# A change to a kernel

A Trainium2 kernel in raw Bass. Each change is traced through the code before it is run; then its result is given, and at the end why.

## The inputs

From the reference program:

~~~python
kernel_name = 'mk_seq_preln_d2_jaxref_r4_7e42b8'
~~~

The reference program's inputs, by name, type and shape:

~~~text
L0_attn_x: float32 [8, 1024, 256]
L0_attn_w_qkv: float32 [256, 768]
L0_attn_w_out: float32 [256, 256]
L0_ffn_proj: float32 [256, 16]
L0_ffn_C1: float32 [16, 128]
L0_ffn_Win1: float32 [257, 128]
L0_ffn_Wout1: float32 [1024, 128]
L0_ffn_C2: float32 [16, 128]
L0_ffn_Win2: float32 [1025, 128]
L0_ffn_Wout2: float32 [256, 128]
L1_attn_Wq_down: float32 [256, 1024]
L1_attn_Wk_down: float32 [256, 1024]
L1_attn_Wv_down: float32 [256, 1024]
L1_attn_Wq_up_c: float32 [64, 8]
L1_attn_Wq_up_e: float32 [64, 8]
L1_attn_Wk_up_c: float32 [64, 8]
L1_attn_Wk_up_e: float32 [64, 8]
L1_attn_Wv_up: float32 [64, 16]
L1_attn_Wc: float32 [256, 256]
L1_ffn_Ws1: float32 [256, 128]
L1_ffn_Ws2: float32 [128, 256]
L1_ffn_W1: float32 [8, 256, 128]
L1_ffn_W2: float32 [8, 128, 256]
L1_ffn_Wr: float32 [256, 8]
~~~

## The kernel

This version passes the check below. Parts that the changes do not touch are left out, as marked.

~~~python
import concourse.bass as bass
from concourse import mybir
from concourse.alu_op_type import AluOpType as ALU
from contextlib import ExitStack
F32 = mybir.dt.float32
BF16 = mybir.dt.bfloat16
ACT = mybir.ActivationFunctionType
AX = mybir.AxisListType
P = 128
BANK = 512
LN_EPS = 1e-5
NEG = -1.0e30
LOWEST = -3.0e38
B, T, D = 8, 1024, 256
H = 16
DH = D // H
TT = T // P
KD = D // P
NC = T // BANK
TPC = TT // NC
L = 64
E0, R, O = 16, 128, 1024
OC = O // P
NE, FE = 8, 128
# ... lines 25 to 45 left out
SETUP_COPIES = (11, 10)
PACK_S, PACK_T = True, True
BANKS = (0, 1, 2, 3, 4, 6, 7)
SETUP_BANKS = 5
# ... lines 50 to 55 stand in the diff
    return max(P * j, BANK * c), BANK * (c + 1)
def key_tiles(c):
    return range(TPC * (c + 1))
def attention_passes():
# ... lines 60 to 75 left out
def normalisation(n, b, c):
    return [([("rstd", n, b, c)], "+xn"), ([("norm", n, b, c, 0)], ""), ([("norm", n, b, c, 1)], ""),
            ([("xt", n, b, c, 0)], ""), ([("xt", n, b, c, 1)], "-xn")]
def projection(b, l, c):
    steps = normalisation(2 * l, b, c)
    for m in range(2):
        for w in range(2):
            steps += [([("qk_", b, l, c, m, w)], "" if m or w else "+scratch"), ([("qk", b, l, c, m, w)], "")]
    old = values_before(b, l, c)
    if old:
        steps.append(("after", ("pv", UNIT[old[0], old[1], NG - 1, old[2]], TT - 1)))
    for tp in range(TPC // 2):
        steps += [([("v_", b, l, c, tp)], ""), ([("v", b, l, c, tp)], "")]
    return steps + [("after", ("p2", b, l, c, 1, 0)), ("after", ("p2", b, l, c, 1, 1)), ([], "-scratch")]
def splits(b, l, c, w):
    steps = []
    for m in range(2):
        steps.append(("after", ("qk", b, l, c, m, w)))
        steps += [([(kind, b, l, c, m, w)], "") for kind in (("rot", "add", "p0") if l else ()) + ("rest", "p1", "p2")]
    return steps
def attended(b, l, c):
    steps = [([("yt", b, l, c, 0)], ""), ([("yt", b, l, c, 1)], "")]
    for tp in range(TPC // 2):
        steps += [([("ao_", b, l, c, tp)], ""), ([("ao", b, l, c, tp)], "")]
# ... lines 100 to 109 stand in the diff
    for tp in range(TPC // 2):
        steps.append(([("fo", b, c, tp)], "-scratch" if tp else ""))
# ... lines 112 to 118 stand in the diff
    before = [("after", ("out", n // NC, n % NC))] if n >= 0 else []
    return before + [([("load", b, c)], ""), ([("stat", b, c)], "")]
TIMES = {
    "most": (0.0, ("DVE", 0.19)), "mx": (0.0, ("POOL", 1.15)),
    "load": (0.0, ("SP", 6.0)), "stat": (0.0, ("DVE", 2.2)), "rstd": (0.0, ("POOL", 1.35)), "norm": (0.0, ("ACT", 0.8)),
    "xt": (0.44, ("ACT", 0.6)), "yt": (0.44, ("ACT", 0.6)), "qk_": (0.86,), "qk": (0.86, ("ACT", 0.9)),
# ... lines 125 to 141 stand in the diff
            for p, width in score_parts(i) for h in range(0, HG, packed(width))]
def packed(width):
    return {P: 4, 2 * P: 2}.get(width, 1) if PACK_S else 1
# ... lines 145 to 150 left out
def windows():
    out = [([], [], loaded(0, 0) + loaded(0, 1) + projection(0, 0, 0)), ([(0, 0, 0)], [], projection(0, 0, 1))]
    for b in range(B):
        more = b + 1 < B
        ahead = loaded(b + 1, 0) + projection(b + 1, 0, 0) if more else []
        second = (loaded(b + 1, 1) + projection(b + 1, 0, 1) if more else []) + [("after", ("fo", b, 1, 1))] + projection(b, 1, 1)
        first = [("after", ("fo", b, 0, 1))] + projection(b, 1, 0)
        if b:
            out.append(([(b, 0, 1)], attended(b, 0, 0) + attended(b - 1, 1, 0) + first_ffn(b, 0) + second_ffn(b - 1, 0), []))
            out.append(([(b - 1, 1, 1)], attended(b, 0, 1) + first_ffn(b, 1), first + ahead))
            out.append(([(b, 1, 0)] + ([(b + 1, 0, 0)] if more else []), attended(b - 1, 1, 1) + second_ffn(b - 1, 1), second))
        else:
            out.append(([(0, 0, 1)], attended(0, 0, 0) + first_ffn(0, 0), ahead + first))
            out.append(([(0, 1, 0), (1, 0, 0)], attended(0, 0, 1) + first_ffn(0, 1), second))
    out.append(([(B - 1, 1, 1)], attended(B - 1, 1, 0) + second_ffn(B - 1, 0), []))
    out.append(([], attended(B - 1, 1, 1) + second_ffn(B - 1, 1), []))
    return out
class Plan:
    def __init__(self):
        self.order, self.at = [], {}
        self.pe, self.busy = 0.0, {"ACT": 0.0, "DVE": 0.0, "POOL": 0.0, "SP": 0.0}
        self.chains, self.ready, self.locks = [[] for _ in range(5)], [0.0] * 5, {}
        self.free, self.used, self.place = [0.0 if b >= SETUP_BANKS else NEVER for b in BANKS], [0] * len(BANKS), {}
        self.ring, self.st, self.stepped, self.steps, self.pvs, self.held = [], [], 0, {}, [], []
        self.parts, self.rows, self.out, self.moving = {}, {}, {}, 0.0
        self.s_unit, self.s_items, self.waiting, self.outputs, self.s_first, self.loads = 0, score_items(0), [], [], {}, {}
        self.done, self.open, self.next_load = {}, [0, 0], 0
    def put(self, item, end):
        self.order.append(item)
        self.at[item] = end
# ... lines 181 to 202 left out
        for item in step[0]:
# ... lines 204 to 218 left out
    def give(self, n):
        items, lock = self.chains[n].pop(0)
        through = self.ready[n]
        start = self.ready[n]
        spent = 0.0
        for item in items:
# ... lines 225 to 246 left out
            if item[0] == "mx":
                self.waiting.append((item[1], time + MARGIN))
# ... lines 249 to 282 left out
    def score(self):
        item = self.s_items.pop(0)
        u, i, h, p = item[1:]
        width = dict(score_parts(i))[p]
# ... lines 287 to 327 left out
        self.steps[u, j] = end
# ... lines 329 to 342 left out
        if any(item not in self.at for item in values):
# ... lines 344 to 383 left out
def program_order():
# ... lines 385 to 402 left out
    while main or todo or any(plan.chains) or plan.held or plan.outputs:
# ... lines 404 to 444 left out
        if plan.waiting:
            choices.append((max(plan.waiting[0][1], plan.ring_time()), RANK['mt'], plan.max_rows, ()))
        if plan.outputs and plan.may_normalise(plan.outputs[0][0]):
            choices.append((max(plan.outputs[0][1], plan.ring_time()), RANK['nm'], plan.normalise, ()))
        for n in range(2, 5):
            if plan.head(n):
                choices.append((plan.chain_time(n), 9, "wait", ()))
        if plan.may_load(plan.next_load):
            choices.append((max(plan.parts[key] for key in needed(plan.next_load)), 9, "wait", ()))
        for n in range(2):
            time = plan.chain_time(n)
            if time is not None and not takes_time(plan.head(n)):
                choices.append((time, 9, "wait", ()))
# ... lines 458 to 510 left out
    for item in ORDER:
        if item[0] in kinds:
# ... lines 513 to 528 left out
for _kind, *_key in ORDER:
# ... lines 530 to 533 left out
    elif _kind == "fo" and _key[2] == TPC // 2 - 1:
        VAR[2, _key[0], _key[1]] = len(VAR)
ENT = ordinals("epow")
MT = ordinals("mt")
MOST = ordinals("most")
KEEP = ordinals("keep")
UP = ordinals("up")
# ... lines 541 to 549 left out
def turned_slot(key):
    return 1 if key[0] == "xt" and key[1] in (0, 2) else 0
def plan_transposed():
    before, kept, readers, last = {}, {}, {}, {}
    for item in ORDER:
        kind = item[0]
        if kind in ("xt", "yt") and item[4] == 0:
            key = item[:4]
            old = last.get(turned_slot(key))
            if old:
                before[key], kept[key] = readers[old], old
# ... lines 561 to 569 stand in the diff
    return before, kept
T_BEFORE, T_KEPT = plan_transposed()
def x_slot(b, c):
    return (NC * b + c) % X_SLOTS
# ... lines 574 to 577 left out
def transformer_kernel(nc, x_d, w_qkv_d, w_out_d, proj_d, c1_d, win1_d, wout1_d, c2_d, win2_d, wout2_d,
                       wqd_d, wkd_d, wvd_d, wquc_d, wque_d, wkuc_d, wkue_d, wvu_d, wc_d,
                       ws1_d, ws2_d, w1_d, w2_d, wr_d, cos_d, sin_d, kidx_d, out_d):
    ctx = ExitStack()
    with ctx:
        def sb(name, shape, dt=F32):
            return ctx.enter_context(nc.sbuf_tensor(name, shape, dt))
# ... lines 585 to 587 left out
        turned = sb("turned", [P, 2, KD, BANK])
        scratch = sb("scratch", [P, 8, BANK])
# ... lines 590 to 606 left out
        shift = sb("shift", [P, 4 * NC, TPC])
        minus = sb("minus", [P, 4 * NC, TPC])
        neg_half = sb("neg_half", [P, TPC])
# ... lines 610 to 624 stand in the diff
        sin = sb("sin", [P, T])
        ident = sb("ident", [P, P])
        ident_b = sb("ident_b", [P, P], BF16)
        mask_b = sb("mask_b", [P, BANK], BF16)
        kidx = sb("kidx", [P, 2, E0])
# ... lines 630 to 638 stand in the diff
        flag = sb("flag", [1, 1])
        flag_i = sb("flag_i", [1, 1], mybir.dt.int32)
# ... lines 641 to 647 stand in the diff
        z2 = scratch[:, 7]
        flat = probs[:].rearrange("p a h t -> p (a h t)")
        down = flat[:, 0:3 * KD * H * L].rearrange("p (w k n) -> p w k n", w=3, k=KD)
        dT = flat[:, 3 * KD * H * L:].rearrange("p (i d) -> p i d", d=D)
        early = scratch[:, 4:8].rearrange("p a n -> p (a n)")
        wo1_s = early[:, 0:O].rearrange("p (o r) -> p o r", r=R)
        wo2_s = early[:, O:O + KD * R].rearrange("p (o r) -> p o r", r=R)
        up = early[:, O + KD * R:O + KD * R + 3 * 2 * DH].rearrange("p (w n) -> p w n", w=3)
# ... lines 656 to 659 left out
        kept_d = nc.dram_tensor("kept", [B, NC, P, KD, BANK], F32)
# ... lines 661 to 701 left out
        a_ready = sem("a_ready")
# ... lines 703 to 710 left out
        dve_chain = sem("dve_chain")
# ... lines 712 to 720 left out
        def written(eng, key):
            b, n = PLACE[key]
            eng.wait_ge(full[b], n + 1)
        def arrived(eng, key):
            written(eng, key)
            return t_bank[PLACE[key][0]]
        def read_out(key):
            return drained[PLACE[key][0]]
        def in_sbuf(eng, key):
            b, n = PLACE[key]
            eng.wait_ge(drained[b], n + 1)
# ... lines 732 to 742 left out
        def _(sp):
# ... lines 744 to 763 left out
            def load_stack(u):
# ... lines 765 to 768 left out
                if u >= NBUF:
                    written(sp, last_transposed(u - NBUF, key_tiles(UNITS[u - NBUF][3])[-1]))
                loaded, i, n = stk_loaded[u % NBUF], u % NBUF, BANK * (c + 1)
                heads = slice(HG * g, HG * (g + 1))
                q = q_d[b][l][heads, :, :, BANK * c:BANK * (c + 1)]
                for r in range(2):
                    rows = slice(ROWS_T * r, ROWS_T * (r + 1))
# ... lines 776 to 781 left out
            def load_max(u):
                in_sbuf(sp, ("mt", u))
                sp.dma_start(stk_q[ROWS_S:ROWS, u % NBUF], mT[:]).then_inc(m_loaded, 16)
            def keep(b, c):
                for kd in range(KD):
                    in_sbuf(sp, ("xt", 3, b, c, kd))
                sp.dma_start(kept_d[b, c], turned[:, turned_slot(("xt", 3))]).then_inc(kept, 16)
            def store_x(b, c):
                in_sbuf(sp, ("down", b, c, 1))
# ... lines 791 to 794 left out
            for w, d in enumerate((wqd_d, wkd_d, wvd_d)):
                sp.dma_start(down[:, w], d.rearrange("(k p) n -> p k n", p=P)).then_inc(fold_loaded, 16)
# ... lines 797 to 800 left out
            for odd in range(2):
                part = up[L * odd:L * (odd + 1), :, DH * odd:DH * (odd + 1)]
                sp.dma_start(part[:, 0, 0:hd], wquc_d).then_inc(fold_loaded, 16)
                sp.dma_start(part[:, 0, hd:DH], wque_d).then_inc(fold_loaded, 16)
                sp.dma_start(part[:, 1, 0:hd], wkuc_d).then_inc(fold_loaded, 16)
                sp.dma_start(part[:, 1, hd:DH], wkue_d).then_inc(fold_loaded, 16)
# ... lines 807 to 820 stand in the diff
            assert len(weights) == WEIGHT_LOADS
            late = [weights]
            def load_weights():
                for dst, src in late[0]:
                    sp.dma_start(dst, src).then_inc(w_loaded, 16)
            for kind, *key in ORDER:
# ... lines 827 to 837 left out
                elif kind == "keep":
                    keep(*key)
# ... lines 840 to 847 left out
            with sp.If(routed > 0):
# ... lines 849 to 851 left out
                for n in range(NC * B):
# ... lines 853 to 855 left out
                    sp.wait_ge(g_add, NE * (n + 1))
# ... lines 857 to 859 left out
        def _(pe):
            def claim(key):
                b, n = PLACE[key]
                if n:
                    pe.wait_ge(drained[b], n)
                return t_bank[b], full[b]
            def tile(key):
                b = PLACE[key][0]
                return t_bank[b], full[b]
            def xT(n, b, c, kd):
                return turned[:, turned_slot(("xt", n)), kd, :]
            def need_xT(n, b, c):
                for kd in range(KD):
                    in_sbuf(pe, ("xt", n, b, c, kd))
# ... lines 874 to 905 left out
            def score(u, i, h, p):
                c, slot = UNITS[u][3], u % NBUF
                width = dict(score_parts(i))[p]
# ... lines 909 to 926 left out
            def scores_t(u, j, h):
# ... lines 928 to 932 left out
                cols, width = slice(a - BANK * c, z - BANK * c), z - a
                for k in range(packed_t(j, c)):
                    ins = pe.matmul(out[:, width * k:width * (k + 1)], stk_k[0:ROWS, slot, h + k, P * j:P * (j + 1)],
                                    stk_q[0:ROWS, slot, h + k, cols], start=True, stop=True)
                ins.then_inc(done, 1)
            def weigh_values(u, j):
# ... lines 939 to 941 left out
                else:
                    in_sbuf(pe, last_transposed(u, j))
                if j == 0 and u:
                    pe.wait_ge(o_drained, u)
                if g == 0 and j % TPC == 0:
                    for tp in range(TPC // 2):
                        in_sbuf(pe, ("v", b, l, j // TPC, tp))
                a, z = query_range(j, c)
                cols, v = slice(a - BANK * c, z - BANK * c), v_slot(b, l, j // TPC)
# ... lines 951 to 954 left out
            def normalise(u):
                out, done = claim(("nm", u))
                pe.wait_ge(o_drained, u + 1)
                for i in range(TPC):
                    ins = pe.transpose(out[:, P * i:P * (i + 1)], oT[:, u % 2, P * i:P * (i + 1)], ident[:])
                ins.then_inc(done, 1)
            def transposed_y(b, l, c, kd):
                in_sbuf(pe, ("nm", LAST_UNIT[b, l, c]))
                pt, done = claim(("yt", b, l, c, kd))
                for i in range(TPC):
                    ins = pe.transpose(pt[:, P * i:P * (i + 1)], y[:, PASS[b, l, c] % 2, i, P * kd:P * (kd + 1)], ident[:])
                ins.then_inc(done, 1)
            def project_y(i, b, l, c, tp):
                key = ("ao", b, l, c, tp)
                if i == 0:
                    for kd in range(KD):
                        in_sbuf(pe, ("yt", b, l, c, kd))
                    claim(key)
                pt, done = tile(key)
                yT = turned[:, turned_slot(("yt", b))]
# ... lines 975 to 1001 stand in the diff
                    claim(key)
                pt, done = tile(key)
                ins = pe.matmul(pt, w[:, kd, :], xT(n, b, c, kd), start=kd == 0, stop=kd == KD - 1)
                if kd == KD - 1:
                    ins.then_inc(done, 1)
            def hidden(b, c, o):
                if o == 0:
                    in_sbuf(pe, ("h1", b, c))
                pt, done = claim(("hid", b, c, o))
                pe.matmul(pt, wout1T[:, P * o:P * (o + 1)], z1, start=True, stop=True).then_inc(done, 1)
            def second_product(b, c, k):
                in_sbuf(pe, ("hid", b, c, k))
                acc, done = claim(("z", b, c)) if k == 0 else tile(("z", b, c))
                pe.matmul(acc, win2[:, k, :], hsb[k % 3], start=k == 0, stop=k == OC - 1)\
                    .then_inc(h_used if k < OC - 1 else done, 1)
            def last_product(b, c, tp):
                in_sbuf(pe, ("z", b, c))
                pt, done = claim(("fo", b, c, tp))
                for i in range(2):
                    ins = by_token(pt, lambda kd: z2, lambda kd: wout2T[:], i, 2 * tp + i, 1)
                ins.then_inc(done, 1)
            def expert_down(b, c, tp):
                in_sbuf(pe, ("up", b, c))
                pt, done = claim(("down", b, c, tp))
                for i in range(2):
                    ins = by_token(pt, lambda kd: hq[:], lambda kd: ws2[:], i, 2 * tp + i, 1)
                ins.then_inc(done, 1)
            def largest_gate():
                pe.wait_ge(gap_ready, NC * B + 1)
                pt, done = claim(("flag",))
                pe.transpose(pt[0:1, 0:P], gtop[:], ident[:]).then_inc(done, 1)
            def fold():
# ... lines 1034 to 1043 left out
                for w in range(3):
# ... lines 1045 to 1061 left out
                    for kd in range(KD):
                        for a in range(2):
                            ins = pe.transpose(pt[:, D * kd + P * a:D * kd + P * (a + 1)], wT[:, a, P * kd:P * (kd + 1)], ident[:])
                    ins.then_inc(w_full, 1)
                for a in range(2):
                    pt = setup_bank()
                    for i in range(4):
                        ins = pe.transpose(pt[:, P * i:P * (i + 1)], wo1_s[:, 4 * a + i, :], ident[:])
                    ins.then_inc(w_full, 1)
                pt = setup_bank()
                for i in range(KD):
                    ins = pe.transpose(pt[:, P * i:P * (i + 1)], wo2_s[:, i, :], ident[:])
# ... lines 1074 to 1078 left out
            for item in ORDER:
                kind, *key = item
                if kind == "xt":
                    transposed_x(*key)
                elif kind in ("qk_", "qk"):
                    project_qk(kind == "qk", *key)
                elif kind in ("v_", "v"):
# ... lines 1086 to 1097 left out
                    normalise(*key)
                elif kind == "yt":
                    transposed_y(*key)
# ... lines 1101 to 1108 stand in the diff
                    gates(*key)
                elif kind in ("h1_", "h1"):
                    wide_product(kind == "h1", ("h1", *key), 1, *key, win1)
                elif kind == "hid":
                    hidden(*key)
                elif kind == "z":
# ... lines 1115 to 1122 stand in the diff
                    expert_down(*key)
                elif kind == "flag":
                    largest_gate()
# ... lines 1126 to 1128 left out
            with pe.If(routed > 0):
                pe.wait_ge(main_done, 3)
                pe.wait_ge(g_loaded, 32)
                for q, (b, c, e) in enumerate(ROUTED):
# ... lines 1133 to 1136 left out
                    for kd in range(KD):
                        ins = pe.matmul(bank[2], g_w1[:, e, kd, :], turned[:, 0, kd, :], start=kd == 0, stop=kd == KD - 1)
# ... lines 1139 to 1142 left out
                    for t in range(TPC):
                        ins = by_token(bank[t // 2], lambda kd: hq[:], lambda kd: g_w2[:, e, :], t % 2, t, 1)
                    ins.then_inc(g_down, 1)
        @block.scalar
        def _(act):
            def copy_turned(item):
                key, kd = item[:4], item[4]
                if kd == 0 and key in T_BEFORE:
                    b, n = PLACE[T_BEFORE[key]]
                    act.wait_ge(full[b], n + 1)
                    if T_KEPT[key][:2] == ("xt", 3):
                        act.wait_ge(kept, 16 * (KEEP["keep", T_KEPT[key][2], T_KEPT[key][3]] + 1))
                pt = arrived(act, item)
                act.activation(turned[:, turned_slot(key), kd, :], pt, ACT.Copy).then_inc(read_out(item), 1)
            normed = []
            def normalised(n, b, c, a):
                i, src = NC * n + c, x[:, x_slot(b, c)]
                if a == 0:
                    act.wait_ge(ln_rstd, LN["rstd", n, b, c] + 1)
                    if normed:
                        bk, k = PLACE["xt", *normed[-1], KD - 1]
# ... lines 1164 to 1169 left out
            def copy_q(item):
# ... lines 1171 to 1177 left out
                pt = arrived(act, item)
                if l == 0:
                    if o >= PRING:
                        parts_in_dram(act, o - PRING)
                    act.activation(parts[:, o % PRING, 0], pt, ACT.Copy).then_inc(part0_ready, 1)
                act.activation(qf[o % QRING], pt, ACT.Copy).then_inc(read_out(item), 1)
            def part0(*key):
# ... lines 1185 to 1188 left out
                act.activation(parts[:, o % PRING, 0], qf[o % QRING], ACT.Copy).then_inc(part0_ready, 1)
            def part1(*key):
                o = PROJ["qk", *key]
                act.wait_ge(rest_ready, REST["rest", *key] + 1)
                act.activation(parts[:, o % PRING, 1], qf[o % QRING], ACT.Copy).then_inc(part1_ready, 1)
            def copy_v(item):
# ... lines 1195 to 1200 left out
                pt = arrived(act, item)
                act.activation(vaug[:, v_slot(b, l, c), 2 * tp:2 * tp + 2, :, 0:DH],
                               pt.rearrange("p (t h d) -> p t h d", t=2, h=H), ACT.Copy).then_inc(read_out(item), 1)
            def exponentials(u, j, h):
# ... lines 1205 to 1208 left out
                cols = slice(a - BANK * c, z - BANK * c)
                k = packed_t(j, c)
                src = arrived(act, ("st", u, j, h))[:, 0:k * (z - a)].rearrange("q (k w) -> q k w", k=k)
                act.activation(probs[:, step % PBUF, h:h + k, cols], src, ACT.Exp, scale=SCALE)\
                    .then_inc(read_out(("st", u, j, h)), 1)
            def copy_o(u):
                act.wait_ge(pv_done, PV["pv", u, key_tiles(UNITS[u][3])[-1]] + 1)
# ... lines 1216 to 1221 stand in the diff
                    act.wait_ge(h_used, (OC - 1) * ENT["epow", b, c] + o - 2)
                act.activation(hsb[o % 3], arrived(act, item), ACT.Gelu).then_inc(read_out(item), 1)
            def fold():
                units = [0]
                def copy(dst, n=BANK):
# ... lines 1227 to 1234 left out
                    act.activation(dst, src, ACT.Copy).then_inc(w_drained[0], 1)
# ... lines 1236 to 1245 left out
            for item in ORDER:
# ... lines 1247 to 1249 left out
                elif kind in ("xt", "yt"):
# ... lines 1251 to 1259 left out
                elif kind == "p1":
                    part1(*key)
                elif kind == "st":
# ... lines 1263 to 1273 stand in the diff
                elif kind == "hid":
                    gelu(item)
                elif kind == "fo":
                    last_fo[0] = item
                elif kind == "gate":
                    act.wait_ge(gap_ready, UP["up", *key] + 1)
                    act.activation(zsm[:, 1, :], zsm[:, 0, :], ACT.Exp).then_inc(egap_ready, 1)
                elif kind == "up":
# ... lines 1282 to 1284 left out
                    pt = arrived(act, item)
# ... lines 1286 to 1297 left out
        def _(pool):
# ... lines 1299 to 1304 left out
            done(pool.memset(ident[:], 0.0))
            done(pool.affine_select(out=ident[:], in_=ident[:], compare_op=ALU.not_equal, fill=1.0, base=0,
# ... lines 1307 to 1317 left out
            def inverse_root(n, b, c):
# ... lines 1319 to 1322 left out
                pool.tensor_tensor(shift[:, i], minus[:, i], rstd[:, i], ALU.mult).then_inc(ln_rstd, 1)
            def times_cos(*key):
# ... lines 1325 to 1332 left out
                pool.tensor_tensor(qc[w], qf[o % QRING], cos[:, cols], ALU.mult).then_inc(cos_ready, 1)
# ... lines 1334 to 1372 left out
            for kind, *key in ORDER:
# ... lines 1374 to 1387 left out
                elif kind == "epow":
                    pool.wait_ge(ent_var, ENT["epow", *key] + 1)
                    pool.tensor_tensor(zsm[:, 2, :], zsm[:, 1, :], neg_half[:], ALU.pow).then_inc(ent_rstd, 1)
                elif kind == "eroot":
                    pool.wait_ge(delta_ready, ENT["epow", *key] + 1)
                    pool.tensor_tensor(zsm[:, 5, :], zsm[:, 4, :], half[:], ALU.pow).then_inc(root_ready, 1)
        @block.vector
        def _(dve):
# ... lines 1396 to 1415 left out
            def swap_pairs(*key):
# ... lines 1417 to 1425 left out
                dve.tensor_tensor(qs[w], qs[w], sin[:, BANK * key[2]:BANK * (key[2] + 1)], ALU.mult).then_inc(sin_ready, 1)
            def maximum(u, i, h, p):
# ... lines 1428 to 1430 left out
                width = dict(score_parts(i))[p]
                k = packed(width)
                tile, most = arrived(dve, item)[:, 0:k * width], mx[:, u % 2, h:h + k, i - TPC * c, p]
                if BANK * p + width == P * (i + 1) and k == 1:
                    dve.tensor_tensor_reduce(tile, tile, mask_b[:, BANK - width:BANK], 1.0, LOWEST, ALU.add, ALU.max, most)\
                        .then_inc(read_out(item), 1)
                else:
                    dve.tensor_reduce(most, tile.rearrange("q (k w) -> q k w", k=k), AX.X, ALU.max)\
                        .then_inc(read_out(item), 1)
            def greater(u):
                in_sbuf(dve, score_items(u)[-1])
                dve.tensor_tensor(mx[:, u % 2, :, :, 1], mx[:, u % 2, :, :, 0], mx[:, u % 2, :, :, 1], ALU.max).then_inc(most_ready, 1)
            def max_rows(u):
                pt = arrived(dve, ("mt", u))
                if MT["mt", u]:
                    dve.wait_ge(m_loaded, 16 * MT["mt", u])
                dve.tensor_copy(mT[:], pt[0:NP * HG, 0:BANK // 2].bitcast(BF16)).then_inc(read_out(("mt", u)), 1)
            def normalise(u):
                b, l, g, c = UNITS[u]
                k = PASS[b, l, c]
                if g == 0 and k >= 2:
                    bk, t = PLACE["yt", *PASSES[k - 2], KD - 1]
                    dve.wait_ge(full[bk], t + 1)
                if u:
                    in_sbuf(dve, ("nm", u - 1))
                src = arrived(dve, ("nm", u)).rearrange("q (t h v) -> q t h v", t=TPC, h=HG)
# ... lines 1457 to 1459 left out
                dve.tensor_tensor(dst, src[:, :, :, 0:DH], w, ALU.mult).then_inc(read_out(("nm", u)), 1)
            def add_to_x(item, b, c, tp):
                pt = arrived(dve, item)
                tiles = x[:, x_slot(b, c), 2 * tp:2 * tp + 2, :]
                dve.tensor_tensor(tiles, pt.rearrange("p (t d) -> p t d", t=2), tiles, ALU.add).then_inc(read_out(item), 1)
            def residual(item, n, b, c, tp):
                add_to_x(item, b, c, tp)
                in_sbuf(dve, item)
                statistics(n, c, x[:, x_slot(b, c)], range(2 * tp, 2 * tp + 2))
            def wide(v):
                return v.rearrange("p (t a) -> p t a", a=1).broadcast_to([P, TPC, E0])
            def every(v):
                return v.rearrange("p (a k) -> p a k", a=1).broadcast_to([P, TPC, E0])
            zs, zq = cum[:, 0, 0:TPC, :], cum[:, 0, TPC:2 * TPC, :]
# ... lines 1474 to 1480 stand in the diff
                in_sbuf(dve, item)
                link(dve.tensor_tensor(zt[:], zc[:], zc[:], ALU.mult))
                link(dve.tensor_reduce(zsm[:, 1, :], zt[:], AX.X, ALU.add))
                dve.tensor_scalar(zsm[:, 1, :], zsm[:, 1, :], 1.0 / E0, LN_EPS, ALU.mult, ALU.add).then_inc(ent_var, 1)
            def entmax(b, c, part):
                n = ENT["epow", b, c]
                if part == 1:
                    dve.wait_ge(ent_rstd, n + 1)
                    link(dve.scalar_tensor_tensor(zc[:], zc[:], 0.5, wide(zsm[:, 2, :]), ALU.mult, ALU.mult))
                    link(dve.tensor_reduce(zsm[:, 0, :], zc[:], AX.X, ALU.max))
                    link(dve.tensor_tensor(zc[:], zc[:], wide(zsm[:, 0, :]), ALU.subtract))
                elif part == 2:
                    for t in range(TPC):
                        ins = dve.max(zs[:, t, 0:8], zc[:, t, :])
                    link(ins)
                    for t in range(TPC):
                        ins = dve.match_replace(zt[:, t, :], zs[:, t, 0:8], zc[:, t, :], LOWEST)
# ... lines 1498 to 1501 left out
                elif part == 3:
                    link(dve.tensor_tensor(zq, zs, zs, ALU.mult))
                    a = cum[:, 0]
                    for r, s in enumerate((1, 2)):
                        z = cum[:, 1 + r % 2]
                        dve.tensor_copy(z[:, :, 0:s], a[:, :, 0:s])
                        link(dve.tensor_tensor(z[:, :, s:E0], a[:, :, s:E0], a[:, :, 0:E0 - s], ALU.add))
                        a = z
                elif part == 4:
                    a = cum[:, 2]
                    for r, s in enumerate((4, 8)):
                        z = cum[:, 1 + r % 2]
                        dve.tensor_copy(z[:, :, 0:s], a[:, :, 0:s])
                        link(dve.tensor_tensor(z[:, :, s:E0], a[:, :, s:E0], a[:, :, 0:E0 - s], ALU.add))
                        a = z
                    inv = kidx[:, 1, :].rearrange("p (a k) -> p a k", a=1).broadcast_to([P, 2 * TPC, E0])
                    link(dve.tensor_tensor(cum[:, 1], a, inv, ALU.mult))
                    link(dve.tensor_tensor(zt[:], mean, mean, ALU.mult))
                    link(dve.tensor_tensor(zt[:], zt[:], square, ALU.subtract))
                    link(dve.tensor_tensor(zt[:], zt[:], one_k, ALU.add))
                elif part == 5:
                    link(dve.tensor_scalar(zt[:], zt[:], 1e-34, None, ALU.max))
                    link(dve.tensor_tensor(zw[:], mean, zs, ALU.subtract))
                    link(dve.scalar_tensor_tensor(zw[:], zw[:], 0.0, zw[:], ALU.max, ALU.mult))
# ... lines 1526 to 1528 left out
                    link(dve.tensor_tensor(zt[:], zw[:], zt[:], ALU.mult))
                    dve.tensor_reduce(zsm[:, 4, :], zt[:], AX.X, ALU.add).then_inc(delta_ready, 1)
                    link(dve.tensor_tensor(zw[:], zw[:], mean, ALU.mult))
                    link(dve.tensor_reduce(zsm[:, 3, :], zw[:], AX.X, ALU.add))
                    link(dve.tensor_tensor(zc[:], zc[:], wide(zsm[:, 3, :]), ALU.subtract))
# ... lines 1534 to 1547 stand in the diff
                    ins = dve.max(zt[:, t, 0:8], zc[:, t, 0:NE])
                link(ins)
                dve.tensor_tensor(zsm[:, 0, :], zt[:, :, 1], zt[:, :, 0], ALU.subtract).then_inc(gap_ready, 1)
            def gates(b, c):
                g = gate[:, b, TPC * c:TPC * (c + 1)]
                dve.wait_ge(egap_ready, UP["up", b, c] + 1)
# ... lines 1554 to 1556 left out
                link(dve.tensor_tensor(g, zc[:, :, 0:NE], zt[:, :, 0:1].broadcast_to([P, TPC, NE]), ALU.is_ge))
                link(dve.tensor_tensor(g, g, zsm[:, 2, :].rearrange("p (t a) -> p t a", a=1).broadcast_to([P, TPC, NE]), ALU.mult))
                n = UP["up", b, c]
# ... lines 1560 to 1562 left out
            def square_relu(item):
                n = UP[item]
                pt = arrived(dve, item)
                dve.wait_ge(relu_ready, n + 1)
                if n:
                    bk, k = PLACE["down", *sorted_up[n - 1], 1]
                    dve.wait_ge(full[bk], k + 1)
                dve.scalar_tensor_tensor(hq[:], pt, 0.0, hr[:], ALU.max, ALU.mult).then_inc(hq_ready, 1)
                dve.wait_ge(hq_ready, n + 1)
                dve.sem_inc(read_out(item), 1)
            sorted_up = [item[1:] for item in UP]
            def any_routed(item):
                pt = arrived(dve, item)
# ... lines 1576 to 1578 left out
                dve.sem_inc(read_out(item), 1)
            def fold():
# ... lines 1581 to 1593 left out
                        copy(dT[:, 2 * a:2 * a + 2, :])
                    copy(wT)
                    copy(wqkv[1][:, :, D * w:D * (w + 1)])
# ... lines 1597 to 1602 stand in the diff
                dve.memset(stk_k[ROWS_A:P, i, :, :], -1.0)
            dve.memset(o_bank, 0.0)
            dve.wait_ge(pool_chain, 8)
            dve.drain().then_inc(ready0, 1)
            for item in ORDER:
# ... lines 1608 to 1627 left out
                elif kind == "fo":
                    residual(item, 2, *key)
                elif kind == "logit":
                    centred_logits(item)
                elif kind == "ent":
                    entmax(*key)
                elif kind == "h1":
# ... lines 1635 to 1638 left out
                elif kind == "route":
# ... lines 1640 to 1642 left out
                elif kind == "up":
# ... lines 1644 to 1651 left out
            with dve.If(routed > 0):
                for q, (b, c, e) in enumerate(ROUTED):
                    dve.wait_ge(g_relu, q + 1)
                    dve.scalar_tensor_tensor(hq[:], bank[2], 0.0, hr[:], ALU.max, ALU.mult).then_inc(g_square, 1)
# ... lines 1656 to 1694 left out
~~~

## The check

Each version is built for the chip and then run in the instruction-level simulator with its race detector on. The run must end, and the outputs must be finite and agree with the reference within bounds. A version can fail by a data race, a semaphore race, a deadlock, NaN or inf, wrong values, a read of memory that it has not written, or a refusal by the build. The simulator fills memory that was never written with NaN and refuses most reads of bytes that still belong to an earlier tile.

## Change 1, to the kernel above

~~~diff
--- before.py
+++ after.py
@@ -50,6 +50,7 @@
 S_MOST, ST_MOST = 4, 3
 MARGIN = 2.0
 HOLD = 0
+STRIP = 32
 def score_parts(i):
     return [(p, min(BANK, P * (i + 1) - BANK * p)) for p in range(NC) if P * (i + 1) > BANK * p]
 def query_range(j, c):
@@ -100,10 +101,10 @@
     return [("after", ("nm", UNIT[b, l, NG - 1, c]))] + steps
 def first_ffn(b, c):
     steps = normalisation(1, b, c)
-    steps += [([("logit_", b, c)], ""), ([("logit", b, c)], ""), ([("epow", b, c)], "")]
+    steps += [([("lg", b, c)], ""), ([("logit", b, c)], ""), ([("epow", b, c)], "")]
     steps += [([("ent", b, c, k)], "") for k in range(1, 6)]
     steps += [([("eroot", b, c)], ""), ([("ent", b, c, 6)], ""), ([("at", b, c)], "+scratch"),
-              ([("g", b, c, 0)], ""), ([("g", b, c, 1)], ""), ([("h1_", b, c)], ""), ([("h1", b, c)], "")]
+              ([("g", b, c, 0), ("g", b, c, 1)], ""), ([("h1_", b, c)], ""), ([("h1", b, c)], "")]
     for o in range(OC + 1):
         steps += [([("hid", b, c, o)], "+gelu" if o == 0 else "")] if o < OC else []
         steps += [([("z", b, c, o - 1)], "-gelu" if o == OC else "")] if o else []
@@ -112,7 +113,7 @@
     return steps
 def second_ffn(b, c):
     return normalisation(3, b, c) + [
-        ([("keep", b, c)], ""), ([("route_", b, c)], ""), ([("route", b, c)], ""), ([("up_", b, c)], ""), ([("up", b, c)], ""),
+        ([("keep", b, c)], ""), ([("rt", b, c)], ""), ([("route", b, c)], ""), ([("up_", b, c)], ""), ([("up", b, c)], ""),
         ([("gate", b, c)], ""), ([("down", b, c, 0)], ""), ([("down", b, c, 1), ("out", b, c)], "")]
 def loaded(b, c):
     n = NC * b + c - X_SLOTS
@@ -125,17 +126,17 @@
     "rot": (0.0, ("DVE", 1.5), ("POOL", 1.0)), "add": (0.0, ("POOL", 1.2)), "p0": (0.0, ("ACT", 0.63)),
     "rest": (0.0, ("POOL", 1.16)), "p1": (0.0, ("ACT", 0.63)), "p2": (0.0, ("POOL", 1.16)),
     "v_": (0.86,), "v": (0.86, ("ACT", 0.6)), "ao_": (0.86,), "ao": (0.86, ("DVE", 1.9)),
-    "logit_": (0.89,), "logit": (0.89, ("DVE", 1.7)), "epow": (0.0, ("POOL", 1.0)), "ent": (0.0, ("DVE", 1.6)),
-    "eroot": (0.0, ("POOL", 1.0)), "at": (0.44, ("ACT", 0.6)), "g": (1.05, ("ACT", 0.6)), "h1_": (0.86,),
+    "lg": (0.55, ("ACT", 0.3)), "logit": (0.11, ("DVE", 1.7)), "epow": (0.0, ("POOL", 1.0)), "ent": (0.0, ("DVE", 1.6)),
+    "eroot": (0.0, ("POOL", 1.0)), "at": (0.44, ("ACT", 0.6)), "g": (0.55, ("ACT", 0.6)), "h1_": (0.86,),
     "h1": (0.86, ("DVE", 0.75)), "hid": (0.86, ("ACT", 0.6)), "z": (0.86,), "fo": (0.86, ("DVE", 1.9)),
-    "keep": (0.0,), "route_": (0.89,), "route": (0.89, ("DVE", 1.1)), "up_": (0.86,), "up": (0.86, ("ACT", 0.6), ("DVE", 0.75)),
+    "keep": (0.0,), "rt": (0.55, ("ACT", 0.3)), "route": (0.11, ("DVE", 1.1)), "up_": (0.86,), "up": (0.86, ("ACT", 0.6), ("DVE", 0.75)),
     "gate": (0.0, ("ACT", 0.3), ("DVE", 1.6)), "down": (0.86, ("DVE", 0.7)), "out": (0.0,),
 }
 OVERLAP = {"ACT": 0.1, "DVE": 0.08, "POOL": 0.0, "SP": 0.0}
 SEEN = 0.06
 HOP = 0.2
 NEVER = 1e9
-TILES = ("xt", "yt", "qk_", "v_", "ao_", "logit_", "at", "g", "h1_", "fo", "route_", "up_", "down")
+TILES = ("xt", "yt", "qk_", "v_", "ao_", "lg", "logit", "at", "g", "h1_", "fo", "rt", "route", "up_", "down")
 def score_items(u):
     b, l, g, c = UNITS[u]
     return [("s", u, i, h, p) for i in reversed(range(TPC * c, TPC * (c + 1)))
@@ -561,9 +562,9 @@
             last[turned_slot(key)] = key
         if kind in ("qk", "v"):
             readers["xt", 2 * item[2], item[1], item[3]] = item
-        elif kind in ("logit", "h1"):
+        elif kind in ("lg", "h1"):
             readers["xt", 1, item[1], item[2]] = item
-        elif kind in ("route", "up"):
+        elif kind in ("rt", "up"):
             readers["xt", 3, item[1], item[2]] = item
         elif kind == "ao":
             readers["yt", item[1], item[2], item[3]] = item
@@ -610,15 +611,15 @@
         half = sb("half", [P, TPC])
         wqkv = [sb(f"wqkv{l}", [P, KD, 3 * D]) for l in range(2)]
         wo = [sb(f"wo{l}", [P, KD, D]) for l in range(2)]
-        projw = sb("projw", [P, KD, E0])
-        c12 = sb("c12", [E0, 2, R])
+        projw = sb("projw", [P, KD, STRIP])
+        c12 = sb("c12", [STRIP + E0, R])
         win1 = sb("win1", [P, KD, R])
         bias1 = sb("bias1", [P, 1])
         wout1T = sb("wout1T", [R, O])
         win2 = sb("win2", [P, OC, R])
         bias2 = sb("bias2", [P, 1])
         wout2T = sb("wout2T", [R, D])
-        wr = sb("wr", [P, KD, NE])
+        wr = sb("wr", [P, KD, STRIP])
         ws1 = sb("ws1", [P, KD, FE])
         ws2 = sb("ws2", [P, D])
         cos = sb("cos", [P, T])
@@ -630,9 +631,10 @@
         zsm = sb("zsm", [P, 6, TPC])
         zc = sb("zc", [P, TPC, E0])
         zt = sb("zt", [P, TPC, E0])
-        zu = sb("zu", [P, TPC, E0])
+        narrow = sb("narrow", [P, P])
         zw = sb("zw", [P, TPC, E0])
         cum = sb("cum", [P, 3, 2 * TPC, E0])
+        zu = cum[:].rearrange("p a t e -> p (a t e)")[:, 0:TPC * (STRIP + E0)].rearrange("p (t e) -> p t e", t=TPC)
         gate = sb("gate", [P, B, TT, NE])
         gmax = sb("gmax", [P, NC * B])
         gtop = sb("gtop", [P, 1])
@@ -641,7 +643,7 @@
         qf = [scratch[:, i] for i in range(QRING)]
         qs = [scratch[:, QRING + i] for i in range(SRING)]
         qc = [scratch[:, QRING + SRING + i] for i in range(SRING)]
-        aT = scratch[0:E0, 0]
+        aT = scratch[0:STRIP + E0, 0]
         gsb = [scratch[:, 1], scratch[:, 2]]
         z1 = scratch[:, 3]
         hsb = [scratch[:, 4 + i] for i in range(3)]
@@ -807,14 +809,14 @@
                 sp.dma_start(part[:, 2], wvu_d).then_inc(fold_loaded, 16)
             weights = [
                 (wo[0][:], w_out_d.rearrange("(k p) n -> p k n", p=P)),
-                (projw[:], proj_d.rearrange("(k p) n -> p k n", p=P)),
-                (c12[:, 0], c1_d), (c12[:, 1], c2_d),
+                (projw[:, :, 0:E0], proj_d.rearrange("(k p) n -> p k n", p=P)),
+                (c12[0:E0], c1_d), (c12[STRIP:STRIP + E0], c2_d),
                 (win1[:], win1_d[0:D, :].rearrange("(k p) r -> p k r", p=P)),
                 (bias1[:], win1_d[D:D + 1, :].rearrange("a r -> r a")),
                 (win2[:], win2_d[0:O, :].rearrange("(o p) r -> p o r", p=P)),
                 (bias2[:], win2_d[O:O + 1, :].rearrange("a r -> r a")),
                 (wo[1][:], wc_d.rearrange("(k p) n -> p k n", p=P)),
-                (wr[:], wr_d.rearrange("(k p) n -> p k n", p=P)),
+                (wr[:, :, 0:NE], wr_d.rearrange("(k p) n -> p k n", p=P)),
                 (ws1[:], ws1_d.rearrange("(k p) f -> p k f", p=P)),
                 (ws2[:], ws2_d), (cos[:], cos_d), (sin[:], sin_d), (kidx[:], kidx_d),
             ]
@@ -975,27 +977,29 @@
                 ins = by_token(pt, lambda kd: yT[:, kd, :], lambda kd: wo[l][:, kd, :], i, 2 * tp + i, KD)
                 if i:
                     ins.then_inc(done, 1)
-            def small_product(a, key, n, b, c, w, width):
-                if a == 0:
-                    need_xT(n, b, c)
-                    claim(key)
-                pt, done = tile(key)
-                for i in range(2 * a, 2 * a + 2):
-                    for kd in range(KD):
-                        ins = pe.matmul(pt[:, width * i:width * (i + 1)], xT(n, b, c, kd)[:, P * i:P * (i + 1)], w[:, kd, :],
+            def narrow_product(key, n, b, c, w):
+                need_xT(n, b, c)
+                pt, done = claim(key)
+                for kd in range(KD):
+                    for t in range(TPC):
+                        ins = pe.matmul(pt[STRIP * t:STRIP * (t + 1), 0:P], w[:, kd, :], xT(n, b, c, kd)[:, P * t:P * (t + 1)],
                                         start=kd == 0, stop=kd == KD - 1)
-                if a:
-                    ins.then_inc(done, 1)
+                ins.then_inc(done, 1)
+            def by_tokens_again(key, source):
+                in_sbuf(pe, source)
+                pt, done = claim(key)
+                pe.transpose(pt[:, 0:P], narrow[:], ident[:]).then_inc(done, 1)
             def transposed_a(b, c):
                 pe.wait_ge(a_ready, ENT["epow", b, c] + 1)
                 pt, done = claim(("at", b, c))
                 for i in range(TPC):
-                    ins = pe.transpose(pt[0:E0, P * i:P * (i + 1)], zu[:, i, :], ident[:])
+                    ins = pe.transpose(pt[0:STRIP + E0, P * i:P * (i + 1)], zu[:, i, :], ident[:])
                 ins.then_inc(done, 1)
             def gates(b, c, n):
                 in_sbuf(pe, ("at", b, c))
                 pt, done = claim(("g", b, c, n))
-                pe.matmul(pt, c12[:, n, :], aT, start=True, stop=True).then_inc(done, 1)
+                strip = slice(STRIP * n, STRIP * n + E0)
+                pe.matmul(pt, c12[strip], aT[strip], start=True, stop=True).then_inc(done, 1)
             def wide_product(kd, key, n, b, c, w):
                 if kd == 0:
                     need_xT(n, b, c)
@@ -1101,8 +1105,10 @@
                 elif kind in ("ao_", "ao"):
                     pe.wait_ge(w_loaded, 16 * WEIGHT_LOADS)
                     project_y(kind == "ao", *key)
-                elif kind in ("logit_", "logit"):
-                    small_product(kind == "logit", ("logit", *key), 1, *key, projw, E0)
+                elif kind == "lg":
+                    narrow_product(item, 1, *key, projw)
+                elif kind == "logit":
+                    by_tokens_again(item, ("lg", *key))
                 elif kind == "at":
                     transposed_a(*key)
                 elif kind == "g":
@@ -1115,8 +1121,10 @@
                     second_product(*key)
                 elif kind == "fo":
                     last_product(*key)
-                elif kind in ("route_", "route"):
-                    small_product(kind == "route", ("route", *key), 3, *key, wr, NE)
+                elif kind == "rt":
+                    narrow_product(item, 3, *key, wr)
+                elif kind == "route":
+                    by_tokens_again(item, ("rt", *key))
                 elif kind in ("up_", "up"):
                     wide_product(kind == "up", ("up", *key), 3, *key, ws1)
                 elif kind == "down":
@@ -1216,6 +1224,12 @@
                 if u >= 2:
                     written(act, ("nm", u - 2))
                 act.activation(oT[:, u % 2], o_bank, ACT.Copy).then_inc(o_drained, 1)
+            last_narrow = []
+            def copy_narrow(item):
+                if last_narrow:
+                    written(act, last_narrow[-1])
+                last_narrow.append(("logit" if item[0] == "lg" else "route", *item[1:]))
+                act.activation(narrow[:], arrived(act, item)[:, 0:P], ACT.Copy).then_inc(read_out(item), 1)
             def gelu(item):
                 b, c, o = item[1:]
                 if o >= 3:
@@ -1263,11 +1277,13 @@
                     exponentials(*key)
                 elif kind == "o":
                     copy_o(*key)
+                elif kind in ("lg", "rt"):
+                    copy_narrow(item)
                 elif kind == "at":
                     done = len([1 for it in ORDER[:ORDER.index(item)] if it[0] == "p2"])
                     act.wait_ge(parts_ready, done)
                     pt = arrived(act, item)
-                    act.activation(aT, pt[0:E0, :], ACT.Copy).then_inc(read_out(item), 1)
+                    act.activation(aT, pt[0:STRIP + E0, :], ACT.Copy).then_inc(read_out(item), 1)
                 elif kind == "g":
                     pt = arrived(act, item)
                     act.activation(gsb[key[2]], pt, ACT.Copy).then_inc(read_out(item), 1)
@@ -1474,7 +1490,7 @@
             mean, square = cum[:, 1, 0:TPC, :], cum[:, 1, TPC:2 * TPC, :]
             one_k, count = every(kidx[:, 1, :]), every(kidx[:, 0, :])
             def centred_logits(item):
-                pt = arrived(dve, item)[:, 0:TPC * E0].rearrange("p (t e) -> p t e", t=TPC)
+                pt = arrived(dve, item)[:, 0:P].rearrange("p (t e) -> p t e", t=TPC)[:, :, 0:E0]
                 link(dve.tensor_reduce(zsm[:, 0, :], pt, AX.X, ALU.add))
                 link(dve.tensor_scalar(zsm[:, 0, :], zsm[:, 0, :], 1.0 / E0, None, ALU.mult))
                 dve.tensor_tensor(zc[:], pt, wide(zsm[:, 0, :]), ALU.subtract).then_inc(read_out(item), 1)
@@ -1534,14 +1550,15 @@
                 else:
                     dve.wait_ge(root_ready, n + 1)
                     link(dve.tensor_tensor(zc[:], zc[:], wide(zsm[:, 5, :]), ALU.add))
-                    dve.scalar_tensor_tensor(zu[:], zc[:], 0.0, zc[:], ALU.max, ALU.mult).then_inc(a_ready, 1)
+                    dve.scalar_tensor_tensor(zu[:, :, 0:E0], zc[:], 0.0, zc[:], ALU.max, ALU.mult)
+                    dve.scalar_tensor_tensor(zu[:, :, STRIP:], zc[:], 0.0, zc[:], ALU.max, ALU.mult).then_inc(a_ready, 1)
             def gated(item, bias, gate_item, dst):
                 pt = arrived(dve, item)
                 in_sbuf(dve, gate_item)
                 dve.scalar_tensor_tensor(dst, pt, bias[:, 0:1], gsb[gate_item[3]], ALU.add, ALU.mult).then_inc(read_out(item), 1)
             def router(item):
                 b, c = item[1:]
-                pt = arrived(dve, item)[:, 0:TPC * NE].rearrange("p (t e) -> p t e", t=TPC)
+                pt = arrived(dve, item)[:, 0:P].rearrange("p (t e) -> p t e", t=TPC)[:, :, 0:NE]
                 dve.tensor_copy(zc[:, :, 0:NE], pt).then_inc(read_out(item), 1)
                 in_sbuf(dve, item)
                 for t in range(TPC):
@@ -1597,6 +1614,8 @@
                 for a in range(2):
                     copy(wout1T[:, BANK * a:BANK * (a + 1)])
                 copy(wout2T[:], D)
+            for w in (projw, wr):
+                dve.memset(w[:], 0.0)
             dve.memset(up, 0.0).then_inc(up_zeroed, 1)
             dve.memset(vaug[:], 1.0)
             for i in range(NBUF):
~~~

### Trace

1. Hunks, in order.
 - `STRIP = 32` added.
 - `first_ffn`/`second_ffn`: `logit_`, `route_` become `lg`, `rt`; the two `g` items share one step.
 - `TIMES`, `TILES`: `lg`, `logit`, `rt`, `route` each hold their own PSUM tile.
 - `plan_transposed`: readers renamed.
 - SBUF: `projw`, `wr` widen to 32 columns; `c12` becomes [48, 128]; `zu` becomes a view of `cum`; `narrow` [128, 128] is new; `aT` has 48 partitions.
 - SP: weight destinations become slices.
 - PE: `narrow_product`, `by_tokens_again`, 48-row transposes, `gates` on strips.
 - ACT: `copy_narrow`, 48-row `aT` copy.
 - DVE: new views of logits, two `zu` writes, two memsets.

2. Weights. `w_d` columns 16..31 of `projw` and 8..31 of `wr` are never loaded by SP. Who writes them? `for w in (projw, wr): dve.memset(w[:], 0.0)` at the engine's top level, outside `fold`. Could the memset overwrite a loaded weight? The next DVE instruction is `dve.memset(up, 0.0).then_inc(up_zeroed, 1)`. The Trainium skill states that VectorE's queue is strict FIFO, so that increment follows both memsets. SP loads parts of `up` before it can reach `load_weights`; its wait on `up_zeroed` would stand in left-out lines 797-800, and the old kernel's `up` needs it equally. The chain is memset, `up_zeroed`, SP, `w_loaded`, and PE waits for `w_loaded` at the first `ao_`, which precedes `lg`. The list still has 15 entries, two of them for `c12`, so the count is unchanged.

3. `narrow_product`. For t = 0, 1, 2, 3 the output is `pt[0:32]`, `[32:64]`, `[64:96]`, `[96:128]`, columns 0..127, with K = 128, M = 32, N = 128. Order is kd 0 over all t, then kd 1 over all t. Four groups are open at once in one bank: does one `start` wipe another's partial sum? The Trainium skill (PSUM) has the zero region as the bank times the written 32-partition quadrants, and groups in different quadrants independent. Each t owns one quadrant, so kd 1 adds to its own kd 0. Starts 0/32/64/96 are legal column tiles, and column tiles may share a bank. The single increment is on the last matmul (kd 1, t 3), and matmuls complete in program order, so all eight are covered.

4. `narrow`. ACT copies all 128 partitions and 128 columns: rows 32t+16..32t+31 hold products of zero weights, hence zero and written. First trip: `last_narrow` is empty, no wait. Second trip: `written(act, last_narrow[-1])` waits for the transpose of the previous logit or route, the only reader. PE's transpose waits with `in_sbuf(pe, source)`. Is there a cycle? ACT's wait points to an earlier item in ORDER, and PE's wait to `lg` before `logit`; everything points backwards.

5. Layout after the transpose: `narrow[32t+e, n]` goes to `pt[n, 32t+e]`. `"p (t e) -> p t e"` with t = 4 over 128 columns gives e of 32, and `[:, :, 0:16]` or `[:, :, 0:8]` picks the real experts. Token n of tile t lands on partition n, as `zc` needs.

6. Banks. `full` gets one increment for `lg` and one for `logit`; `drained` gets one from `copy_narrow` and one from `centred_logits` (or `router`). Each is its own entry in `TILES`, so the ordinals balance. Two `g` tiles in one step: the placement code for a step is left out. On the printed part `claim` takes each key separately, and ACT drains g 0 and then g 1 without needing anything later, so the pair adds no cycle of its own even if both used one bank.

7. `zu` as a view of `cum`. `cum` is 3*8*16 = 384 floats; `zu` takes 4*48 = 192: block 0 (`zs`, `zq`) and the first 64 of block 1 (`mean`). Written columns per t are 0..15 and 32..47. Columns 16..31 are read by the transpose; are they unwritten? They lie at floats 16-31, 64-79, 112-127 and 160-175. The first two and the third are in block 0, filled by the `zs` steps and `zq`; the last is in `mean`, filled by part 4. They are finite leftovers.

8. Does leftover data reach a result? In the transpose, zu column e becomes output row e, so leftovers occupy rows 16..31 of `pt` and of `aT`. `gates` uses `strip` 0:16 and 32:48 only. `c12` rows 16..31 are unwritten and lie outside both slices. No wrong value arises.

9. Do the `zu` writes destroy something still needed? The last printed reader of `cum` is `link(dve.tensor_tensor(zw[:], zw[:], mean, ...))`, followed by linked steps on `zsm` and `zc`. The two `scalar_tensor_tensor` read `zc` only. The first has no increment, but the second, later on the same FIFO, carries `a_ready`, so PE sees both.

10. Next owner of `cum`: part 2 of the next entmax writes `zs` while PE might still be transposing the old `zu`. Is that a data race? The old `zu` was overwritten only in part 6, so the margin has shrunk. Between them on DVE stands `gated` for `h1`: `in_sbuf(dve, gate_item)` waits for ACT's copy of a g tile, which waits for PE's g matmul, issued after all four transposes. The sequence of the `first_ffn` calls keeps `h1` ahead of the following `ent`. The printed writers between, such as `router` and `gates`, do not touch `cum`. The race closes.

11. Strip matmuls. `c12[32:48]` with `aT[32:48]` both start at partition 32, K = 16, M = 128, N = 512: a legal row tile with equal starts. g 0 and g 1 use different row tiles and may overlap; a collision needs one bank at once, and `claim` makes a reused bank wait for its drain. `copy_turned` waits on the reader last in ORDER, still `h1` or `up`, so the rename of `lg`/`rt` leaves no early overwrite.

12. Space per partition: projw +128, c12 -512, wr +192, zu -256, narrow +512, a net +64 bytes; the total cannot be formed from printed lines, and the growth is tiny.

13. No fault follows from the printed lines. The riskiest new access is the reuse of `cum` by `zu` while PE reads it; `in_sbuf(dve, gate_item)` in `gated` closes it. The residual doubt is the left-out planner handling of a two-tile step and the left-out `up_zeroed` wait. The forecast is that the version passes.

Verdict before the run: it passes the check (chance of passing: 83 in 100).

### Result

The version passed the check.

## Why change 1 passed

A near version failed with a data race:

~~~text
RaceCondition: Single-core race (core 0)
READ(cum) without proper synchronization with prior op WRITE(cum) which is DVE instruction #274, but this READ is only synchronized with DVE instructions through #273.
Prior Instruction I-42394 : DVE TensorScalarPtr wait:S[dve_chain]>=23 out=[dt.float32@cum_set+32:[[384, 128], [48, 4], [1, 16]]] in=[dt.float32@zc_set:[[64, 128], [1, 64]], 0, dt.float32@zc_set:[[64, 128], [1, 64]]] op0=AluOpType.max reverse0=False op1=AluOpType.mult reverse1=False apply_transpose=False is_tensor_scalar_addr=False is_scalar_tensor_tensor=True is_tensor_tensor_scan=False negate_second_output=False  update:S[a_ready]++1
[cut]
~~~

From that version to this one:

~~~diff
--- before.py
+++ after.py
@@ -1552,5 +1552,5 @@
                     link(dve.tensor_tensor(zc[:], zc[:], wide(zsm[:, 5, :]), ALU.add))
                     dve.scalar_tensor_tensor(zu[:, :, 0:E0], zc[:], 0.0, zc[:], ALU.max, ALU.mult)
-                dve.scalar_tensor_tensor(zu[:, :, STRIP:], zc[:], 0.0, zc[:], ALU.max, ALU.mult).then_inc(a_ready, 1)
+                    dve.scalar_tensor_tensor(zu[:, :, STRIP:], zc[:], 0.0, zc[:], ALU.max, ALU.mult).then_inc(a_ready, 1)
             def gated(item, bias, gate_item, dst):
                 pt = arrived(dve, item)
~~~

The riskiest point is that `zu` is now a view of `cum`, the buffer in which entmax parts 2 to 5 keep `zs`, `zq`, `mean` and `square`. The view may be written only when those are dead, and `a_ready` may rise only once per entmax. Both hold because the two `scalar_tensor_tensor` writes stand in the last branch, behind `dve.wait_ge(root_ready, n + 1)`. PE waits for `ENT["epow", b, c] + 1`, one increment per call of that branch, before it transposes `zu`. The second write carries the increment.

The near version has that second write one level out, so every part runs it. It then overwrites columns 32 to 47 of each tile's `zu` inside live `cum` data and raises `a_ready` each time. The message shows this write: `cum_set+32`, `[[48, 4], [1, 16]]`, `S[a_ready]++1`, DVE #274. The reader is cut. It is likely a later entmax part on VectorE, since the write adds nothing to `dve_chain`, though PE's transpose is possible too.

The rule comes from the message: a read must be ordered after the last write, and order through #273 does not cover #274. The Trainium skill also says that VectorE's own queue order does not make a read after a write safe.

The trace in hindsight. The forecast was right. Steps 7 to 10 decided it: they place `zu` inside `cum` and order its readers and next writers. Step 9 never counted `a_ready` per entmax call or noted that the branch nesting matters, which is what the near version breaks.

Step 2: "`w_d` columns" names nothing in the code; the buffers are `projw` and `wr`.

Step 2's `up_zeroed` wait, step 6's placement of a two-tile step, and step 10's order of `h1` before the next `ent` rest on left-out lines. The pass settles these for the simulated run; a chip run is not run.

To carry over. When a scratch tensor becomes a view of another working buffer, check that each write to the view sits in the branch where the old contents are dead, and that its semaphore rises exactly as often as the reader's wait counts.
